# A change to a kernel

A Trainium2 kernel in raw Bass. Each change is traced through the code before it is run; then its result is given, and at the end why.

## The inputs

From the reference program:

~~~python
kernel_name = 'mk_macaron_d2_jaxref_r4_87f14c'
~~~

The reference program's inputs, by name, type and shape:

~~~text
L0_attn_x: float32 [4, 1024, 256]
L0_attn_W_qkv: float32 [768, 256]
L0_attn_W_o: float32 [256, 256]
L0_ffn_W_router: float32 [256, 4]
L0_ffn_W1: float32 [4, 256, 1024]
L0_ffn_b1: float32 [4, 1024]
L0_ffn_Wo: float32 [1024, 256]
L0_ffn_bo: float32 [256]
L0_ffn_ln_gamma: float32 [256]
L0_ffn_ln_beta: float32 [256]
L1_attn_Wqkv: float32 [256, 768]
L1_attn_bqkv: float32 [768]
L1_attn_gamma_q: float32 [256]
L1_attn_beta_q: float32 [256]
L1_attn_gamma_k: float32 [256]
L1_attn_beta_k: float32 [256]
L1_attn_Wo: float32 [256, 256]
L1_attn_bo: float32 [256]
L1_ffn_w_gate: float32 [704, 256]
L1_ffn_w_up: float32 [704, 256]
L1_ffn_w_down: float32 [256, 704]
~~~

## The kernel

This version passes the check below. Parts that the changes do not touch are left out, as marked.

~~~python
from contextlib import ExitStack
import concourse.bass as bass
from concourse import mybir
F32 = mybir.dt.float32
BF16 = mybir.dt.bfloat16
I32 = mybir.dt.int32
U32 = mybir.dt.uint32
ALU = mybir.AluOpType
ACT = mybir.ActivationFunctionType
AX = mybir.AxisListType
P = 128
BATCH, SEQ, D = 4, 1024, 256
TOKENS = BATCH * SEQ
TILES = TOKENS // P
BT = SEQ // P
KD = D // P
HEADS, HD = 16, 16
HG = 4
GROUPS = HEADS // HG
ITS = BATCH * GROUPS
EXPERTS, INNER = 4, 1024
KI = INNER // P
SLOTS = TILES + EXPERTS - 1
FI = 704
KF = -(-FI // P)
BLOCK = 16
LN_EPS = 1e-5
# ... lines 28 to 30 left out
SROWS = HD * len(QROWS)
def pipeline(eng, n, stages, unroll=2, loop=True):
    deepest = max(stage[0] for stage in stages)
    head = -(-(deepest + 2) // unroll) * unroll
    tail = n - n % unroll
    def step(s, static, phase):
        for k, stage, *every in stages:
            p = (phase - k) % unroll
            if (not static or 0 <= s - k < n) and (not every or p % every[0] == 0):
                stage(s - k, p)
    for s in range(min(head, n + deepest)):
        step(s, True, s % unroll)
    if not loop:
        tail = head
    elif tail > head:
        with eng.Fori(head, tail - unroll + 1, unroll) as s:
            for u in range(unroll):
                step(s + u if u else s, False, u)
    for s in range(max(tail, head), n + deepest):
        step(s, True, s % unroll)
def reuse(eng, sem, t, per=1, back=2):
    if not isinstance(t, int) or t >= back:
        eng.wait_ge(sem, (t - back + 1) * per)
class Chain:
    def __init__(self, eng, sem, per, pause=None, tiles=1):
        self.eng, self.sem, self.per, self.pause, self.tiles = eng, sem, per, pause, tiles
    def at(self, t):
        self.base, self.n = t * self.per, 0
        return self
    def done(self, ins):
        self.n += 1
        assert self.n <= self.per * self.tiles
        ins.then_inc(self.sem, 1)
    def link(self, ins):
        self.done(ins)
        self.eng.wait_ge(self.sem, self.base + self.n)
    def end(self):
        assert self.n == self.per * self.tiles, self.n
# ... lines 69 to 71 left out
def take_moments(dve, c, x, stats, moments, eps):
    dve.memset(c.pause, 0.0)
    c.link(dve.bn_stats(stats, x))
    dve.memset(c.pause, 0.0)
    c.link(dve.bn_aggr(moments, stats))
    c.done(dve.tensor_scalar(moments[:, 1:2], moments[:, 1:2], eps, None, ALU.add))
# ... lines 78 to 88 left out
def setup_phase(nc, st, sem):
    made, zeroed = sem("setup_made"), sem("setup_zeroed")
    loaded, filled = st.weights_loaded, st.slots_filled
    with nc.Block() as block:
        @block.sync
        def _(sp):
            x = st.x_in.rearrange("(t p) d -> p t d", p=P)
            for q in range(4):
                sp.dma_start(st.X[:, q * 8:q * 8 + 8, :], x[:, q * 8:q * 8 + 8, :]).then_inc(st.x_loaded[q], 16)
            sp.dma_start(st.w_router[:], st.router_in.rearrange("(k p) e -> p k e", p=P)).then_inc(loaded, 16)
            for row, src in ((st.bo_moe, st.bo_in), (st.gamma, st.gamma_in), (st.beta, st.beta_in)):
                sp.dma_start(row[:], src.partition_broadcast(P)).then_inc(loaded, 16)
            for w, src in ((st.wo_attn, st.wo_attn_in),):
                sp.dma_start(w[:], src.rearrange("(g p) d -> p g d", p=P)).then_inc(loaded, 16)
            sp.dma_start(st.w_qkv[:], st.qkv_in.rearrange("(k p) d -> p k d", p=P)).then_inc(loaded, 16)
# ... lines 104 to 111 stand in the diff
            pool.memset(st.ident_bf[:], 0.0).then_inc(made, 1)
            pool.memset(st.ones[:], 1.0).then_inc(made, 1)
            pool.memset(st.upper[:], 1.0).then_inc(made, 1)
            pool.memset(st.hide_k_after_q[:], 0.0).then_inc(made, 1)
            pool.memset(st.hide_q_before_k[:], 0.0).then_inc(made, 1)
            pool.memset(st.pick_sum[:], 0.0).then_inc(made, 1)
# ... lines 118 to 134 left out
            pool.iota(st.iota_i[:], pattern=[[1, SLOTS]], base=0, channel_multiplier=0).then_inc(made, 1)
# ... lines 136 to 139 left out
        def _(dve):
            dve.memset(st.zeros[:], 0.0).then_inc(zeroed, 1)
def route_phase(nc, st, sem, tag, after_attention):
    normed, turned, evacuated = sem(tag + "normed"), sem(tag + "turned"), sem(tag + "evacuated")
    moment, rooted = sem(tag + "moment"), sem(tag + "rooted")
# ... lines 145 to 147 left out
    counted, sorting, placed, scattered = (sem(tag + n) for n in ("counted", "sorting", "placed", "scattered"))
    x_ready, halved = sem(tag + "x_ready"), sem(tag + "halved")
    MOMENTS = 4 if after_attention else 3
    with ExitStack() as ctx:
        sb = lambda n, s, d=F32: ctx.enter_context(nc.sbuf_tensor(tag + n, s, d))
        ps = lambda n, s, d=F32: ctx.enter_context(nc.psum_tensor(tag + n, s, d))
        xn = [sb(f"xn{i}", [P, D]) for i in (0, 1)]
        stats = [sb(f"stats{i}", [P, 6]) for i in (0, 1)]
        moments = [sb(f"moments{i}", [P, 2]) for i in (0, 1)]
        rstd = [sb(f"rstd{i}", [P, 1]) for i in (0, 1)]
        xnT = [sb(f"xnT{i}", [P, KD, P]) for i in (0, 1)]
# ... lines 159 to 167 left out
        filled = sb("filled", [P, EXPERTS, TILES])
# ... lines 169 to 178 left out
        fp4 = fp4_weights(nc, st, sem, ctx, psA) if after_attention else None
        block = ctx.enter_context(nc.Block())
        @block.sync
        def _(sp):
            if after_attention:
                with sp.Fori(0, BATCH) as b:
                    with sp.Fori(0, BT - 1, 2) as pair:
                        for p in (0, 1):
                            sp.wait_ge(ot_used, b * BT + pair + p + 1)
                            src = st.attn_t[b, :, :, bass.ds((pair + p) * P, P)]
                            sp.dma_start(ot[p][:], src.rearrange("g p q -> p g q")).then_inc(ot_in[p], 16)
# ... lines 190 to 196 left out
        def _(dve):
            chain = Chain(dve, moment, MOMENTS, st.pause[:])
            def measure(t, p):
                c = chain.at(t)
                reuse(dve, rooted, t)
                if not after_attention:
                    dve.wait_ge(x_ready, t + 1)
                else:
                    dve.wait_ge(projected, t + 1)
                    c.link(dve.tensor_tensor(st.X[:, t, :], psA[p][:, 0:D], st.X[:, t, :], ALU.add))
                take_moments(dve, c, st.X[:, t, :], stats[p][:], moments[p][:], LN_EPS)
                c.end()
            def norm(t, p):
                dve.wait_ge(rooted, t + 1)
                reuse(dve, turned, t)
                reuse(dve, kept, t)
                normalize(dve, xn[p][:], st.X[:, t, :], moments[p][:], rstd[p][:]).then_inc(normed, 1)
# ... lines 214 to 220 stand in the diff
            s.link(dve.tensor_tensor(hit[:].rearrange("p e t -> p t e"), logits[:],
                                     best[:].unsqueeze(2).broadcast_to([P, TILES, EXPERTS]), ALU.is_ge))
            s.done(dve.tensor_copy(onehot[:, 0, :], hit[:, 0, :]))
            s.link(dve.tensor_scalar(left[:], hit[:, 0, :], -1.0, 1.0, ALU.mult, ALU.add))
            for e in range(1, EXPERTS):
# ... lines 226 to 230 left out
            s.done(dve.tensor_copy(rank[:].rearrange("p e t -> p (e t)"), psN[:, 0:ET]))
            s.link(dve.tensor_copy(total[:].rearrange("p e t -> p (e t)"), psN[:, ET:2 * ET]))
            for e in range(EXPERTS):
                s.done(dve.tensor_tensor_scan(running[:, e, :], st.ones[:, 0:TILES], total[:, e, :], 0.0,
                                              ALU.mult, ALU.add))
# ... lines 236 to 245 left out
            for e in range(EXPERTS):
                base = rank[:, e, :]
                ins = dve.scalar_tensor_tensor(out=filled[:, e, :], in0=first[:, e:e + 1].broadcast_to([P, TILES]),
# ... lines 249 to 269 left out
        def _(act):
            def evacuate(t, p):
                act.wait_ge(turned, t + 1)
                reuse(act, logit, t)
                act.activation(xnT[p][:].rearrange("p k q -> p (k q)"), psT[p][:, 0:D],
                               ACT.Copy).then_inc(evacuated, 1)
            pipeline(act, TILES, [(0, evacuate)])
            if after_attention:
                fp4.scalar(act)
        @block.gpsimd
        def _(pool):
            def root(t, p):
                pool.wait_ge(moment, MOMENTS * (t + 1))
                reuse(pool, normed, t)
                pool.tensor_tensor(rstd[p][:], moments[p][:, 1:2], st.minus_half[:], ALU.pow).then_inc(rooted, 1)
            def keep(t, p):
                pool.wait_ge(normed, t + 1)
                pool.tensor_copy(XN[:, t, :], xn[p][:]).then_inc(kept, 1)
# ... lines 288 to 294 stand in the diff
            pool.wait_ge(scattered, 16 * TILES)
        @block.tensor
        def _(pe):
            def project(t, p):
                pe.wait_ge(ot_in[p], 8 * (t - p) + 16)
                reuse(pe, moment, t, MOMENTS)
                for g in range(GROUPS):
                    mm = pe.matmul(psA[p][:, 0:D], ot[p][:, g, :], st.wo_attn[:, g, :],
                                   start=g == 0, stop=g == GROUPS - 1)
                mm.then_inc(projected, 1)
                pe.wait_ge(projected, t + 1)
                pe.sem_inc(ot_used, 1)
            def turn(t, p):
                pe.wait_ge(normed, t + 1)
                reuse(pe, evacuated, t)
# ... lines 310 to 312 left out
            def router(t, p):
                pe.wait_ge(evacuated, t + 1)
                reuse(pe, logit_out, t)
                for k in range(KD):
                    mm = pe.matmul(psL[p][:, 0:EXPERTS], xnT[p][:, k, :], st.w_router[:, k, :],
                                   start=k == 0, stop=k == KD - 1)
                mm.then_inc(logit, 1)
            if after_attention:
# ... lines 321 to 328 stand in the diff
            pe.matmul(psN[:, ET:2 * ET], st.ones[:], oh, start=True, stop=True).then_inc(counted, 1)
            if after_attention:
                fp4.tensor(pe)
def expert_phase(nc, st, sem, tag):
    names = ("turned evacuated up biased gelu gturned gevac down out rooted normed scaled").split()
    turned, evacuated, up, biased, gelu, gturned, gevac, down, out, rooted, normed, scaled = (sem(tag + n) for n in names)
    x_in = [sem(tag + f"x_in{i}") for i in (0, 1)]
    r_in = [sem(tag + f"r_in{i}") for i in (0, 1)]
    stored = [sem(tag + f"stored{i}") for i in (0, 1)]
    w_in = sem(tag + "w_in")
    OUT, SCALE = 5, 2
    with ExitStack() as ctx:
        sb = lambda n, s, d=F32: ctx.enter_context(nc.sbuf_tensor(tag + n, s, d))
        ps = lambda n, s, d=F32: ctx.enter_context(nc.psum_tensor(tag + n, s, d))
# ... lines 343 to 351 left out
        stats = [sb(f"stats{i}", [P, 6]) for i in (0, 1)]
        moments = [sb(f"moments{i}", [P, 2]) for i in (0, 1)]
# ... lines 354 to 360 left out
        def _(sp):
            sp.dma_start(w1[:], st.w1_in.rearrange("(k p) i -> p k i", p=P)).then_inc(w_in, 16)
            def load(t, p):
                reuse(sp, turned, t)
                sp.dma_start(xs[p][:], st.sorted_x[bass.ds(t * P, P), :]).then_inc(x_in[p], 16)
            def load_residual(t, p):
                reuse(sp, out, t, OUT)
                sp.dma_start(xr[p][:], st.sorted_x[bass.ds(t * P, P), :]).then_inc(r_in[p], 16)
            def store(t, p):
                sp.wait_ge(scaled, SCALE * (t + 1))
                sp.dma_start(st.sorted_y[bass.ds(t * P, P), :], yo[p][:]).then_inc(stored[p], 16)
            pipeline(sp, SLOTS, [(0, load), (2, load_residual), (5, store)])
            sp.wait_ge(stored[0], 16 * ((SLOTS + 1) // 2))
            sp.wait_ge(stored[1], 16 * (SLOTS // 2))
        @block.tensor
        def _(pe):
            pe.wait_ge(w_in, 16)
            def turn(t, p):
# ... lines 379 to 383 left out
            def up_proj(t, p):
                pe.wait_ge(evacuated, t + 1)
# ... lines 386 to 407 left out
        def _(act):
            def evacuate(t, p):
                act.wait_ge(turned, t + 1)
                reuse(act, up, t)
                act.activation(xsT[p][:].rearrange("p k q -> p (k q)"), psT[p][:, 0:D],
                               ACT.Copy).then_inc(evacuated, 1)
            def activate(t, p):
                act.wait_ge(biased, t + 1)
                reuse(act, gturned, t)
                act.activation(g[p][:], hb[p][:], ACT.Gelu).then_inc(gelu, 1)
            def evacuate_gelu(t, p):
                act.wait_ge(gturned, t + 1)
                reuse(act, down, t)
                act.activation(gT[p][:].rearrange("p k q -> p (k q)"), psG[:], ACT.Copy).then_inc(gevac, 1)
            pipeline(act, SLOTS, [(0, evacuate), (1, activate), (2, evacuate_gelu)])
        @block.vector
        def _(dve):
            chain = Chain(dve, out, OUT, st.pause[:])
            def bias(t, p):
# ... lines 427 to 429 left out
                dve.tensor_tensor(hb[p][:], psH[:], st.b1[:, bass.ds(e * INNER, INNER)], ALU.add).then_inc(biased, 1)
# ... lines 431 to 440 left out
            def norm(t, p):
                dve.wait_ge(rooted, t + 1)
                normalize(dve, y[p][:], y[p][:], moments[p][:], rstd[p][:]).then_inc(normed, 1)
            pipeline(dve, SLOTS, [(1, bias), (3, finish), (4, norm)])
        @block.gpsimd
        def _(pool):
            chain = Chain(pool, scaled, SCALE)
            def root(t, p):
                pool.wait_ge(out, OUT * (t + 1))
                reuse(pool, normed, t)
                pool.tensor_tensor(rstd[p][:], moments[p][:, 1:2], st.minus_half[:], ALU.pow).then_inc(rooted, 1)
            def scale(t, p):
                c = chain.at(t)
                pool.wait_ge(normed, t + 1)
                if not isinstance(t, int) or t >= 2:
                    pool.wait_ge(stored[p], 8 * (t - p))
                c.link(pool.tensor_tensor(yo[p][:], y[p][:], st.gamma[:], ALU.mult))
                c.done(pool.tensor_tensor(yo[p][:], yo[p][:], st.beta[:], ALU.add))
                c.end()
            pipeline(pool, SLOTS, [(0, root), (1, scale)])
class Gather:
    def __init__(self, st, sem, tag, group):
        self.st, self.group, self.arrived = st, group, sem(tag + "arrived")
        self.landed = [sem(tag + f"landed{i}") for i in (0, 1)]
    def start(self, pool, g):
        for t in range(g * self.group, (g + 1) * self.group):
            pool.indirect_dma_start(self.st.gathered[:, t, :], None, self.st.sorted_y[:, :],
                                    bass.IndirectOffsetOnAxis(ap=self.st.slot[:, t:t + 1], axis=0)
                                    ).then_inc(self.landed[g % 2], 16)
    def relay(self, pool, g):
        pool.wait_ge(self.landed[g % 2], 16 * self.group * (g // 2 + 1))
        pool.sem_inc(self.arrived, self.group)
# ... lines 473 to 511 stand in the diff
                reuse(dve, turned, g, G)
                for j in range(G):
                    normalize(dve, xn[p][:, j, :], st.X[:, g * G + j, :], moments[p][:, j, :],
                              rstd[p][:, j:j + 1]).then_inc(normed, 1)
            def take_rest(g, p):
                for c in range(CH):
# ... lines 518 to 545 stand in the diff
                for c in range(CH):
                    sp.wait_ge(cut, g * CH + c + 1)
                    side, half = c // KD, c % KD
# ... lines 549 to 558 stand in the diff
                for j in range(G):
                    pe.wait_ge(normed, g * G + j + 1)
                    if not isinstance(g, int) or g > 0 or j >= 2:
                        pe.wait_ge(evacuated, g * G + j - 1)
                    for k in range(KD):
                        mm = pe.transpose(psT[j % 2][:, k * P:(k + 1) * P], xn[p][:, j, k * P:(k + 1) * P],
                                          st.ident[:])
                    mm.then_inc(turned, 1)
# ... lines 567 to 583 stand in the diff
        @block.scalar
        def _(act):
            def evacuate(g, p):
                reuse(act, v_ready, g, G)
                for j in range(G):
                    act.wait_ge(turned, g * G + j + 1)
# ... lines 590 to 608 stand in the diff
    (scored, reduced, maxed, max_turned, max_out, paired, raised, expd, weighted, o_out, summed, sums_out, inverted,
     scaled, v_set, padded) = (sem(tag + n) for n in names)
    stacked = [sem(tag + f"stacked{i}") for i in (0, 1)]
    max_in = [sem(tag + f"max_in{i}") for i in (0, 1)]
    stored = [sem(tag + f"stored{i}") for i in (0, 1)]
    PARTS = len(QROWS)
# ... lines 615 to 620 left out
    MAX = 4
    with ExitStack() as ctx:
        sb = lambda n, s, d=F32: ctx.enter_context(nc.sbuf_tensor(tag + n, s, d))
        ps = lambda n, s, d=F32: ctx.enter_context(nc.psum_tensor(tag + n, s, d))
# ... lines 625 to 634 left out
        on = [sb(f"on{i}", [P, SEQ]) for i in (0, 1)]
        psS = [ps(f"psS{i}", [P, 512]) for i in (0, 1)]
        psE = [ps(f"psE{i}", [P, SEQ]) for i in (0, 1)]
        psO = ps("psO", [P, SEQ])
# ... lines 639 to 669 left out
        def _(sp):
            def load(it, p):
                for side, stack, rows in ((0, sq, QROWS), (1, sk, KROWS)):
                    for r, part in enumerate(rows):
                        src = st.qk_parts[part, side, bass.ds(it, 1), :, :].rearrange("o (h d) t -> d (o h) t", d=HD)
                        sp.dma_start(stack[p][r * HD:(r + 1) * HD, :, :], src).then_inc(stacked[p], 16)
            def store(it, p):
                sp.wait_ge(scaled, it + 1)
                sp.dma_start(st.attn_t.rearrange("b g p q -> (b g) p q")[bass.ds(it, 1), :, :]
                             .rearrange("o p q -> (o p) q"), on[p][:]).then_inc(stored[p], 16)
            def pair(it, p):
                sp.wait_ge(reduced, (it + 1) * RING)
                n = HG * BT
                for a in (0, 1):
                    dst = sq[p][SROWS + a:SROWS + a + 1, :, :].rearrange("o h (t q) -> o (h t) q", q=P)
                    sp.dma_start(dst, maxT[p][a * n:(a + 1) * n, :]).then_inc(max_in[p], 16)
# ... lines 686 to 700 left out
        def _(pool):
# ... lines 702 to 707 left out
            def set_v(it, p):
                if not isinstance(it, int) or it >= 2:
                    pool.wait_ge(weighted, BT * (it - 1))
                pool.tensor_copy(va[p][:, :, :, 0:HD], st.V[:, it, :, :].rearrange("p k (h d) -> p k h d", d=HD)
                                 ).then_inc(v_set, 1)
            def scale(it, p):
                pool.wait_ge(inverted, INVERT * (it + 1))
                if not isinstance(it, int) or it >= 2:
                    pool.wait_ge(stored[p], 8 * (it - p))
# ... lines 717 to 725 left out
        def _(pe):
# ... lines 727 to 759 left out
            def weigh(it, p, kt, qt):
                if qt == kt:
                    pe.wait_ge(expd, it * BT * HG + HG * (kt + 1))
                    if kt == 0:
                        pe.wait_ge(v_set, 4 + it + 1)
                        if not opening(it):
                            pe.wait_ge(sums_out, it)
                cols = slice(qt * P, (qt + 1) * P)
                for h in range(HG):
                    mm = pe.matmul(psO[32 * h:32 * h + 32, cols], va[p][:, kt, h, :],
                                   PT[(kt * HG + h) % (2 * HG)][:, cols], start=kt == 0 and qt % HG == 0,
                                   stop=kt == qt, skip_group_check=True)
                if qt == BT - 1:
                    mm.then_inc(weighted, 1)
# ... lines 774 to 798 left out
        def _(dve):
            chain = Chain(dve, maxed, MAX)
# ... lines 801 to 847 left out
        def _(act):
            def exps(it, p, kt, heads=range(HG)):
                for h in heads:
                    v = kt * HG + h
                    act.wait_ge(raised, it * BT * HG + v + 1)
                    if h == 0 and (not opening(it) or kt >= 2):
                        act.wait_ge(weighted, it * BT + kt - 1)
                    act.activation(PT[v % (2 * HG)][:, kt * P:], psE[v % 2][:, kt * P:], ACT.Exp,
                                   scale=float(HD) ** -0.5).then_inc(expd, 1)
            def take_out(it, p):
                act.wait_ge(weighted, BT * (it + 1))
                if not opening(it):
                    act.wait_ge(scaled, it)
                act.activation(ou[:], psO[:], ACT.Copy).then_inc(o_out, 1)
            def take_sums(it, p):
# ... lines 863 to 865 left out
                act.activation(sums[:], psO[:], ACT.Copy).then_inc(sums_out, 1)
# ... lines 867 to 882 left out
    c.link(dve.tensor_reduce(scale, x, AX.X, ALU.max, apply_absolute_value=True))
# ... lines 884 to 888 left out
    c.link(dve.scalar_tensor_tensor(out=v, in0=v, scalar=1.0 - 2.0 ** -24, in1=m, op0=ALU.mult, op1=ALU.add))
    return wide(scale)
def fp4_weights(nc, st, sem, ctx, ps):
    loaded, quant, turned, out = (sem("fw_" + n) for n in ("loaded", "quant", "turned", "out"))
    sb = lambda n, s, d=F32: ctx.enter_context(nc.sbuf_tensor("fw_" + n, s, d))
# ... lines 894 to 900 left out
    whole, rest = FI // P, FI % P
# ... lines 902 to 904 left out
        for w, src in ((raw[0], st.w_gate_in), (raw[1], st.w_up_in)):
# ... lines 906 to 908 left out
        for row, src in ((st.lin_bias[:], st.lin_b_in), (st.lin_gamma[:, 0:D], st.lin_gq_in),
                         (st.lin_gamma[:, D:], st.lin_gk_in), (st.lin_beta[:, 0:D], st.lin_bq_in),
                         (st.lin_beta[:, D:], st.lin_bk_in), (st.lin_bo[:], st.lin_bo_in)):
# ... lines 912 to 938 left out
    def scalar(act):
        for n, (i, r, k) in enumerate(pieces):
            act.wait_ge(turned, n + 1)
            if i < 2:
                width = min(P, FI - r * P)
                dst = (st.w_gate, st.w_up)[i][:, k, r * P:r * P + width]
            else:
                width, dst = P, st.w_down[:, k, r * P:(r + 1) * P]
            act.activation(dst, ps[n % 2][:, 0:width], ACT.Copy).then_inc(out, 1)
    parts = Store()
    parts.sync, parts.vector, parts.tensor, parts.scalar = sync, vector, tensor, scalar
    return parts
def fp4_ffn_phase(nc, st, sem, tag, gathers):
# ... lines 952 to 955 left out
    MOMENTS, NORMQ, XD, SIL, HQ, HD2 = 3, 4, 1, 2, 7, 2
    XB, HB = D // BLOCK, FI // BLOCK
    gather, joined = (Gather(st, sem, tag, 2), sem(tag + "joined")) if gathers else (None, None)
    with ExitStack() as ctx:
        sb = lambda n, s, d=F32: ctx.enter_context(nc.sbuf_tensor(tag + n, s, d))
        ps = lambda n, s, d=F32: ctx.enter_context(nc.psum_tensor(tag + n, s, d))
        stats = [sb(f"stats{i}", [P, 2, 6]) for i in (0, 1)]
        moments = [sb(f"moments{i}", [P, 2, 2]) for i in (0, 1)]
# ... lines 964 to 988 left out
        def _(dve):
# ... lines 990 to 994 left out
            def measure(t, p):
                c, i = moment_chain.at(t), p // 2
                reuse(dve, rooted, t, back=4)
                if gathers:
                    dve.wait_ge(gather.arrived, t + 2)
                    pair = st.X[:, bass.ds(t, 2), :]
# ... lines 1001 to 1018 left out
            def add(t, p):
# ... lines 1020 to 1024 left out
        def _(pool):
            x_chain = Chain(pool, xdone, XD, tiles=2)
            h_chain = Chain(pool, hdone, HD2)
            def root(t, p):
# ... lines 1029 to 1060 left out
        def _(act):
            silu_chain = Chain(act, silu, SIL)
            def evacuate(t, p):
# ... lines 1064 to 1073 left out
            def evacuate_h(t, p):
                act.wait_ge(hturned, t + 1)
                reuse(act, down, t)
                act.activation(hqT[p % 2][:].rearrange("p k q -> p (k q)"), psH[:, 0:KF * P], ACT.Copy).then_inc(hevac, 1)
            pipeline(act, TILES, [(5, gate), (7, evacuate_h), (4, evacuate)], unroll=4)
        @block.tensor
        def _(pe):
            pe.wait_ge(padded, 2)
            def turn(t, p):
# ... lines 1083 to 1087 left out
            def gate_up(t, p):
                pe.wait_ge(evacuated, t + 1)
# ... lines 1090 to 1108 left out
def linear_attention_phase(nc, st, sem, tag):
# ... lines 1110 to 1114 left out
    MOMENTS, BIAS, SCALED, AFFINE, KEVAC, MASKED, STATED, DIVIDED, ADDED = 3, 7, 4, 2, 3, 4, 2, 3, 1
    VW = HD + 1
    CW = HEADS // KD * VW
    ROWG = 4
    with ExitStack() as ctx:
        sb = lambda n, s, d=F32: ctx.enter_context(nc.sbuf_tensor(tag + n, s, d))
        ps = lambda n, s, d=F32: ctx.enter_context(nc.psum_tensor(tag + n, s, d))
        two = lambda n, s, d=F32: [sb(f"{n}{i}", s, d) for i in (0, 1)]
        stats, moments, rstd = two("stats", [P, 2, 6]), two("moments", [P, 2, 2]), two("rstd", [P, 2])
        xn, xnT = two("xn", [P, 2, D]), two("xnT", [P, KD, P])
# ... lines 1125 to 1129 left out
        at = two("at", [P, ROWG, 512])
# ... lines 1131 to 1138 left out
        psT, psQ, psW, psO = (ps(n, [P, 512]) for n in ("psT", "psQ", "psW", "psO"))
# ... lines 1140 to 1143 left out
        def _(pool):
# ... lines 1145 to 1155 left out
            for b in range(HEADS // KD):
# ... lines 1157 to 1165 left out
                for c in range(KD):
                    pool.tensor_copy(bdmask[:, c * CW + b * VW:c * CW + b * VW + HD], a).then_inc(preset, 1)
# ... lines 1168 to 1172 left out
                pool.tensor_tensor(e, e, a[:, 0:1], ALU.add).then_inc(preset, 1)
# ... lines 1174 to 1180 left out
            def root(t, p):
                pool.wait_ge(moment, MOMENTS * (t + 2))
# ... lines 1183 to 1186 left out
            def shift(t, p):
                pool.wait_ge(normed, t - p % 2 + 2)
                pool.tensor_tensor(st.X[:, t, :], st.X[:, t, :], st.lin_bo[:], ALU.add).then_inc(shifted, 1)
            def root_qk(t, p):
                pool.wait_ge(biased, BIAS * (t + 1))
# ... lines 1192 to 1203 left out
        def _(dve):
# ... lines 1205 to 1209 left out
            def measure(t, p):
# ... lines 1211 to 1214 left out
            def norm(t, p):
# ... lines 1216 to 1239 left out
            def bias_qkv(t, p):
                c = bias_chain.at(t)
                dve.wait_ge(qkv, t + 1)
# ... lines 1243 to 1250 left out
                for a in (0, 1):
                    ins = dve.bn_stats(stats2[p % 2][:, a, :], qk[p % 2][:, a, :])
                    (c.link if a else c.done)(ins)
                dve.memset(st.pause[:], 0.0)
                for a in (0, 1):
                    ins = dve.bn_aggr(moments2[p % 2][:, a, :], stats2[p % 2][:, a, :])
# ... lines 1257 to 1259 left out
            def divide(t, p):
                c = divide_chain.at(t)
                dve.wait_ge(weighted, t + 1)
# ... lines 1263 to 1274 left out
            def advance(t, p):
                c = state_chain.at(t)
                c.n = 1
                dve.wait_ge(weighted, t + 1)
                dve.wait_ge(stated, STATED * t + 1)
# ... lines 1280 to 1282 left out
            def add(t, p):
                dve.wait_ge(out, t + 1)
                dve.wait_ge(shifted, t + 1)
                dve.tensor_tensor(st.X[:, t, :], psW[:, 0:D], st.X[:, t, :], ALU.add).then_inc(added, 1)
# ... lines 1287 to 1289 left out
        def _(act):
            kevac_chain = Chain(act, kevac, KEVAC)
            act.wait_ge(preset, 1000)
            def evacuate(t, p):
                act.wait_ge(turned, t + 1)
                reuse(act, qkv, t)
                act.activation(xnT[p % 2][:].rearrange("p k q -> p (k q)"), psT[:, 0:D], ACT.Copy).then_inc(evacuated, 1)
# ... lines 1297 to 1309 left out
            def evacuate_y(t, p):
                act.wait_ge(yturned, t + 1)
                reuse(act, out, t)
                act.activation(yT[p % 2][:].rearrange("p k q -> p (k q)"), psT[:, 0:D], ACT.Copy).then_inc(yevac, 1)
            pipeline(act, TILES, [(6, evacuate_ker), (3, evacuate), (8, evacuate_y), (5, square)], unroll=4)
        @block.tensor
        def _(pe):
            pe.wait_ge(preset, 1000)
            def turn(t, p):
                pe.wait_ge(normed, t + 1)
                reuse(pe, kevac, t, KEVAC, back=3)
                if isinstance(t, int) and 1 <= t < 3:
                    pe.wait_ge(evacuated, t)
# ... lines 1323 to 1325 left out
            def pair(t, p):
                pe.wait_ge(kevac, KEVAC * (t + 1))
                reuse(pe, masked, t, MASKED, back=1)
                for c in range(KD):
                    for rg in range(ROWG):
                        rows = slice(32 * rg, 32 * rg + 32)
# ... lines 1332 to 1364 stand in the diff
                    pe.wait_ge(biased, BIAS * (t + 2) + 2)
                for c in range(KD):
                    mm = pe.matmul(psW[:, c * CW:(c + 1) * CW], ker[p % 2][:, 1, c * P:(c + 1) * P],
                                   vv[p][:, c * (HEADS // KD):(c + 1) * (HEADS // KD), :].rearrange("p h w -> p (h w)"),
                                   start=c == 0, stop=True, skip_group_check=True)
                mm.then_inc(update, 1)
            def out_proj(t, p):
                pe.wait_ge(yevac, t + 1)
                pe.wait_ge(biased, BIAS * (min(t + 5, TILES - 1) if isinstance(t, int) else t + 5) + 2)
                if isinstance(t, int) and t + 5 >= TILES:
                    pe.wait_ge(stated, STATED * min(t + 2, TILES - 1) + 1)
                if isinstance(t, int) and t + 3 >= TILES:
                    pe.wait_ge(added, ADDED * t)
                for k in range(KD):
                    mm = pe.matmul(psW[:, 0:D], yT[p % 2][:, k, :], st.lin_wo[:, k, :], start=k == 0, stop=k == KD - 1)
                mm.then_inc(out, 1)
            def turn_y(t, p):
                pe.wait_ge(divided, DIVIDED * (t + 1))
                pe.wait_ge(evacuated, min(t + 6, TILES) if isinstance(t, int) else t + 6)
                if isinstance(t, int) and t + 5 >= TILES:
                    pe.wait_ge(kevac, KEVAC * min(t + 3, TILES))
                if isinstance(t, int) and t + 2 >= TILES:
# ... lines 1387 to 1390 left out
            def turn_ker(t, p):
                pe.wait_ge(squared, t + 1)
                pe.wait_ge(evacuated, min(t + 3, TILES) if isinstance(t, int) else t + 3)
                reuse(pe, yevac, t, back=3)
                for a in (0, 1):
                    for k in range(KD):
# ... lines 1397 to 1404 stand in the diff
    st.router_in = ins["router_in"]
    st.w1_in = ins["w1_in"]
    st.b1_in = ins["b1_in"]
    st.wo_moe_in = ins["wo_moe_in"]
    st.bo_in = ins["bo_in"]
    st.gamma_in = ins["gamma_in"]
    st.beta_in = ins["beta_in"]
    st.qkv_in = ins["qkv_in"]
    st.wo_attn_in = ins["wo_attn_in"]
    st.w_gate_in = ins["w_gate_in"]
    st.w_up_in = ins["w_up_in"]
    st.w_down_in = ins["w_down_in"]
    st.lin_qkv_in = ins["lin_qkv_in"]
    st.lin_b_in = ins["lin_b_in"]
    st.lin_gq_in = ins["lin_gq_in"]
    st.lin_bq_in = ins["lin_bq_in"]
    st.lin_gk_in = ins["lin_gk_in"]
    st.lin_bk_in = ins["lin_bk_in"]
    st.lin_wo_in = ins["lin_wo_in"]
    st.lin_bo_in = ins["lin_bo_in"]
    def run(phase, *args):
        own = []
        def sem(name):
            own.append(nc.alloc_semaphore(name))
            return own[-1]
# ... lines 1430 to 1432 left out
    st.sorted_x = nc.dram_tensor("sorted_x", [SLOTS * P, D], F32, kind="Internal").ap()
    st.sorted_y = nc.dram_tensor("sorted_y", [SLOTS * P, D], F32, kind="Internal").ap()
    st.qk_parts = nc.dram_tensor("qk_parts", [3, 2, ITS, HG * HD, SEQ], BF16, kind="Internal").ap()
    st.attn_t = nc.dram_tensor("attn_t", [BATCH, GROUPS, P, SEQ], F32, kind="Internal").ap()
    with ExitStack() as ctx:
        def sb(name, shape, dt=F32):
            return ctx.enter_context(nc.sbuf_tensor(name, shape, dt))
        st.X = sb("X", [P, TILES, D])
        st.ident = sb("ident", [P, P])
        st.ident_bf = sb("ident_bf", [P, P], BF16)
        st.ones = sb("ones", [P, P])
        st.upper = sb("upper", [P, P])
        st.hide_k_after_q = sb("hide_k_after_q", [P, P], BF16)
        st.hide_q_before_k = sb("hide_q_before_k", [P, P], BF16)
        st.pick_sum = sb("pick_sum", [P, P])
        st.zeros = sb("zeros", [P, D])
        st.minus_half = sb("minus_half", [P, 1])
        st.half = sb("half", [P, 1])
        st.pause = sb("pause", [P, 1])
        st.w_router = sb("w_router", [P, KD, EXPERTS])
        st.slot = sb("slot", [P, TILES], U32)
        st.expert_of = sb("expert_of", [P, SLOTS], I32)
        st.iota_i = sb("iota_i", [P, SLOTS], I32)
        st.iota_f = sb("iota_f", [P, SLOTS])
        st.weights_loaded = nc.alloc_semaphore("weights_loaded")
        st.slots_filled = nc.alloc_semaphore("slots_filled")
        st.x_loaded = [nc.alloc_semaphore(f"x_loaded{q}") for q in range(4)]
        st.bo_moe = sb("bo_moe", [P, D])
        st.gamma = sb("gamma", [P, D])
        st.beta = sb("beta", [P, D])
        st.w_qkv = sb("w_qkv", [P, KD, 3 * D])
        st.wo_attn = sb("wo_attn", [P, GROUPS, D])
        st.wo_moe = sb("wo_moe", [P, KI, D])
        st.b1 = sb("b1", [P, EXPERTS * INNER])
        run(setup_phase)
        with nc.sbuf_tensor("V", [P, ITS, BT, HG * HD], F32) as st.V:
            with nc.sbuf_tensor("gathered", [P, TILES, D], F32) as st.gathered:
# ... lines 1470 to 1473 left out
        st.w_gate = sb("w_gate", [P, KD, FI])
        st.w_up = sb("w_up", [P, KD, FI])
        st.w_down = sb("w_down", [P, KF, D])
        st.lin_w = sb("lin_w", [P, KD, 3 * D])
        st.lin_wo = sb("lin_wo", [P, KD, D])
        st.lin_bias = sb("lin_bias", [P, 3 * D])
        st.lin_gamma = sb("lin_gamma", [P, 2 * D])
        st.lin_beta = sb("lin_beta", [P, 2 * D])
        st.lin_bo = sb("lin_bo", [P, D])
# ... lines 1483 to 1489 left out
def finish_phase(nc, st, sem, out):
    written = sem("written")
    with nc.Block() as block:
        @block.sync
        def _(sp):
            y = out.rearrange("(t p) d -> p t d", p=P)
            for q in range(4):
                sp.dma_start(y[:, q * 8:q * 8 + 8, :], st.X[:, q * 8:q * 8 + 8, :]).then_inc(written, 16)
            sp.wait_ge(written, 16 * 4)
def kernel(**inputs):
# ... lines 1500 to 1531 left out
    ins = {k: nc.dram_tensor(k, v.shape, _mybir.dt.from_np(v.dtype), kind="ExternalInput").ap()
# ... lines 1533 to 1537 left out
~~~

## The check

Each version is built for the chip and then run in the instruction-level simulator with its race detector on. The run must end, and the outputs must be finite and agree with the reference within bounds. A version can fail by a data race, a semaphore race, a deadlock, NaN or inf, wrong values, a read of memory that it has not written, or a refusal by the build. The simulator fills memory that was never written with NaN and refuses most reads of bytes that still belong to an earlier tile.

## Change 1, to the kernel above

~~~diff
--- before.py
+++ after.py
@@ -104,8 +104,8 @@
             sp.dma_start(st.wo_moe[:], st.wo_moe_in.rearrange("(k p) d -> p k d", p=P)).then_inc(loaded, 16)
             sp.dma_start(st.b1[:], st.b1_in.partition_broadcast(P)).then_inc(loaded, 16)
             sp.wait_ge(zeroed, 1)
-            for j in range(SLOTS):
-                sp.dma_start(st.sorted_x[j * P:(j + 1) * P, :], st.zeros[:]).then_inc(filled, 16)
+            sp.dma_start(st.sorted_x.rearrange("(j p) d -> p j d", p=P),
+                         st.zeros[:].unsqueeze(1).broadcast_to([P, SLOTS, D])).then_inc(filled, 16)
         @block.gpsimd
         def _(pool):
             pool.memset(st.ident[:], 0.0).then_inc(made, 1)
@@ -214,7 +214,7 @@
             def take_logits(t, p):
                 dve.wait_ge(logit, t + 1)
                 dve.tensor_copy(logits[:, t, :], psL[p][:, 0:EXPERTS]).then_inc(logit_out, 1)
-            pipeline(dve, TILES, [(0, measure), (1, norm), (4, take_logits)])
+            pipeline(dve, TILES, [(0, measure), (1, norm), (5, take_logits)])
             s = Chain(dve, sorting, 29).at(0)
             dve.wait_ge(logit_out, TILES)
             s.link(dve.tensor_reduce(best[:], logits[:], AX.X, ALU.max))
@@ -288,7 +288,7 @@
             pipeline(pool, TILES, [(0, root), (1, keep)])
             pool.wait_ge(kept, TILES)
             pool.wait_ge(placed, 6)
-            pool.wait_ge(st.slots_filled, 16 * SLOTS)
+            pool.wait_ge(st.slots_filled, 16)
             for t in range(TILES):
                 pool.indirect_dma_start(st.sorted_x[:, :], bass.IndirectOffsetOnAxis(ap=st.slot[:, t:t + 1], axis=0),
                                         XN[:, t, :], None).then_inc(scattered, 16)
@@ -321,8 +321,10 @@
                 pe.sem_inc(ot_used, 2)
             else:
                 pe.wait_ge(st.weights_loaded, 16 * WEIGHT_LOADS)
-            pipeline(pe, TILES, ([(0, project)] if after_attention else []) +
-                     [(1, turn), (2, router)] if after_attention else [(0, turn), (1, router)])
+            if after_attention:
+                pipeline(pe, TILES, [(0, project), (3, router), (2, turn)])
+            else:
+                pipeline(pe, TILES, [(1, router), (0, turn)])
             pe.wait_ge(sorting, 9)
             oh = onehot[:].rearrange("p e t -> p (e t)")
             pe.matmul(psN[:, 0:ET], st.upper[:], oh, start=True, stop=True)
@@ -473,39 +475,46 @@
 def qkv_phase(nc, st, sem, tag):
     names = "moment rooted normed turned evacuated qk high rest cut v v_out".split()
     moment, rooted, normed, turned, evacuated, qk, high, rest, cut, v_ready, v_out = (sem(tag + n) for n in names)
-    stored = [sem(tag + f"stored{i}") for i in (0, 1)]
     G = 4
     NG = TILES // G
     CH = 2 * D // P
+    stored = [sem(tag + f"stored{c}") for c in range(CH)]
     MOMENTS = 4
     gather = Gather(st, sem, tag, G)
     with ExitStack() as ctx:
         sb = lambda n, s, d=F32: ctx.enter_context(nc.sbuf_tensor(tag + n, s, d))
         ps = lambda n, s, d=F32: ctx.enter_context(nc.psum_tensor(tag + n, s, d))
-        stats = [sb(f"stats{i}", [P, 6]) for i in (0, 1)]
+        stats = [sb(f"stats{i}", [P, G, 6]) for i in (0, 1)]
         moments = [sb(f"moments{i}", [P, G, 2]) for i in (0, 1)]
         rstd = [sb(f"rstd{i}", [P, G]) for i in (0, 1)]
         xn = [sb(f"xn{i}", [P, G, D]) for i in (0, 1)]
         xnT = [sb(f"xnT{i}", [P, KD, G * P]) for i in (0, 1)]
-        hi = [sb(f"hi{i}", [P, G * P], BF16) for i in (0, 1)]
-        mid = [sb(f"mid{i}", [P, G * P], BF16) for i in (0, 1)]
-        low = [sb(f"low{i}", [P, G * P], BF16) for i in (0, 1)]
+        hi = [sb(f"hi{i}", [P, G * P], BF16) for i in range(CH)]
+        mid = [sb(f"mid{i}", [P, G * P], BF16) for i in range(CH)]
+        low = [sb(f"low{i}", [P, G * P], BF16) for i in range(CH)]
         remainder = [sb(f"remainder{i}", [P, G * P]) for i in (0, 1)]
         psT = [ps(f"psT{i}", [P, 512]) for i in (0, 1)]
-        psQ = [ps(f"psQ{i}", [P, 512]) for i in (0, 1)]
+        psQ = [ps(f"psQ{i}", [P, 512]) for i in range(CH)]
         psV = [ps(f"psV{i}", [P, 512]) for i in (0, 1)]
         block = ctx.enter_context(nc.Block())
         @block.vector
         def _(dve):
-            chain = Chain(dve, moment, MOMENTS * G, st.pause[:])
+            chain = Chain(dve, moment, MOMENTS, st.pause[:])
             def measure(g, p):
                 c = chain.at(g)
                 dve.wait_ge(gather.arrived, (g + 1) * G)
                 reuse(dve, normed, g, G)
+                tiles = st.X[:, bass.ds(g * G, G), :]
+                c.link(dve.tensor_tensor(tiles, st.gathered[:, bass.ds(g * G, G), :], tiles, ALU.add))
+                dve.memset(c.pause, 0.0)
                 for j in range(G):
-                    t = g * G + j
-                    c.link(dve.tensor_tensor(st.X[:, t, :], st.gathered[:, t, :], st.X[:, t, :], ALU.add))
-                    take_moments(dve, c, st.X[:, t, :], stats[j % 2][:], moments[p][:, j, :], LN_EPS)
+                    ins = dve.bn_stats(stats[p][:, j, :], st.X[:, g * G + j, :])
+                c.link(ins)
+                dve.memset(c.pause, 0.0)
+                for j in range(G):
+                    ins = dve.bn_aggr(moments[p][:, j, :], stats[p][:, j, :])
+                c.link(ins)
+                c.done(dve.tensor_scalar(moments[p][:, :, 1], moments[p][:, :, 1], LN_EPS, None, ALU.add))
                 c.end()
             def norm(g, p):
                 dve.wait_ge(rooted, g + 1)
@@ -518,28 +527,29 @@
                     dve.wait_ge(high, g * CH + c + 1)
                     if not isinstance(g, int) or g > 0 or c >= 2:
                         dve.wait_ge(cut, g * CH + c - 1)
-                        dve.wait_ge(stored[c % 2], 24 * (g * CH + c - c % 2))
-                    dve.tensor_tensor(remainder[c % 2][:], psQ[c % 2][:], hi[c % 2][:],
+                    if not isinstance(g, int) or g > 0:
+                        dve.wait_ge(stored[c], 48 * g)
+                    dve.tensor_tensor(remainder[c % 2][:], psQ[c][:], hi[c][:],
                                       ALU.subtract).then_inc(rest, 1)
                     dve.wait_ge(rest, 2 * (g * CH + c) + 1)
-                    dve.tensor_copy(mid[c % 2][:], remainder[c % 2][:]).then_inc(rest, 1)
-            pipeline(dve, NG, [(0, measure), (1, norm), (2, take_rest)])
+                    dve.tensor_copy(mid[c][:], remainder[c % 2][:]).then_inc(rest, 1)
+            pipeline(dve, NG, [(0, measure), (1, norm), (3, take_rest)])
         @block.gpsimd
         def _(pool):
             def root(g, p):
-                pool.wait_ge(moment, MOMENTS * G * (g + 1))
+                pool.wait_ge(moment, MOMENTS * (g + 1))
                 reuse(pool, normed, g, G)
                 pool.tensor_tensor(rstd[p][:], moments[p][:, :, 1], st.minus_half[:].broadcast_to([P, G]),
                                    ALU.pow).then_inc(rooted, 1)
             def parts(g, p):
                 for c in range(CH):
                     pool.wait_ge(rest, 2 * (g * CH + c + 1))
-                    if not isinstance(g, int) or g > 0 or c >= 2:
-                        pool.wait_ge(stored[c % 2], 24 * (g * CH + c - c % 2))
-                    pool.tensor_tensor(low[c % 2][:], remainder[c % 2][:], mid[c % 2][:],
+                    if not isinstance(g, int) or g > 0:
+                        pool.wait_ge(stored[c], 48 * g)
+                    pool.tensor_tensor(low[c][:], remainder[c % 2][:], mid[c][:],
                                        ALU.subtract).then_inc(cut, 1)
             pipeline(pool, NG, [(0, lambda g, p: gather.start(pool, g)), (1, lambda g, p: gather.relay(pool, g)),
-                                (2, root), (4, parts)], loop=False)
+                                (2, root), (5, parts)], loop=False)
         @block.sync
         def _(sp):
             def store(g, p):
@@ -549,10 +559,10 @@
                     for part, src in enumerate((hi, mid, low)):
                         dst = st.qk_parts[part, side, bass.ds((g - p) * 2 + 2 * half, 2), :,
                                           p * G * P:(p + 1) * G * P]
-                        sp.dma_start(dst.rearrange("a r t -> (a r) t"), src[c % 2][:]).then_inc(stored[c % 2], 16)
+                        sp.dma_start(dst.rearrange("a r t -> (a r) t"), src[c][:]).then_inc(stored[c], 16)
             pipeline(sp, NG, [(0, store)])
             for s in stored:
-                sp.wait_ge(s, 48 * NG * CH // 2)
+                sp.wait_ge(s, 48 * NG)
         @block.tensor
         def _(pe):
             def turn(g, p):
@@ -567,17 +577,16 @@
             def project(g, p):
                 pe.wait_ge(evacuated, (g + 1) * G)
                 for c in range(CH):
-                    if not isinstance(g, int) or g > 0 or c >= 2:
-                        pe.wait_ge(rest, 2 * (g * CH + c - 2) + 1)
+                    if not isinstance(g, int) or g > 0:
+                        pe.wait_ge(rest, 2 * ((g - 1) * CH + c) + 1)
                     for k in range(KD):
-                        mm = pe.matmul(psQ[c % 2][:], st.w_qkv[:, k, c * P:(c + 1) * P], xnT[p][:, k, :],
+                        mm = pe.matmul(psQ[c][:], st.w_qkv[:, k, c * P:(c + 1) * P], xnT[p][:, k, :],
                                        start=k == 0, stop=k == KD - 1)
                     mm.then_inc(qk, 1)
-                for j in range(G):
-                    if not isinstance(g, int) or g > 0 or j >= 2:
-                        pe.wait_ge(v_out, g * G + j - 1)
+                    if not isinstance(g, int) or g > 0 or c >= 2:
+                        pe.wait_ge(v_out, g * G + c - 1)
                     for k in range(KD):
-                        mm = pe.matmul(psV[j % 2][:, 0:D], xnT[p][:, k, j * P:(j + 1) * P],
+                        mm = pe.matmul(psV[c % 2][:, 0:D], xnT[p][:, k, c * P:(c + 1) * P],
                                        st.w_qkv[:, k, 2 * D:3 * D], start=k == 0, stop=k == KD - 1)
                     mm.then_inc(v_ready, 1)
             pipeline(pe, NG, [(0, turn), (1, project)])
@@ -590,19 +599,17 @@
                     act.activation(xnT[p][:, :, j * P:(j + 1) * P],
                                    psT[j % 2][:, 0:D].rearrange("p (k q) -> p k q", k=KD),
                                    ACT.Copy).then_inc(evacuated, 1)
-            def take_high(g, p):
+            def take(g, p):
                 for c in range(CH):
                     act.wait_ge(qk, g * CH + c + 1)
-                    if not isinstance(g, int) or g > 0 or c >= 2:
-                        act.wait_ge(stored[c % 2], 24 * (g * CH + c - c % 2))
-                    act.activation(hi[c % 2][:], psQ[c % 2][:], ACT.Copy).then_inc(high, 1)
-            def take_v(g, p):
-                for j in range(G):
-                    act.wait_ge(v_ready, g * G + j + 1)
-                    act.activation(st.V[:, bass.ds((g - p) * 2, GROUPS), p * G + j, :],
-                                   psV[j % 2][:, 0:D].rearrange("p (g f) -> p g f", g=GROUPS),
+                    if not isinstance(g, int) or g > 0:
+                        act.wait_ge(stored[c], 48 * g)
+                    act.activation(hi[c][:], psQ[c][:], ACT.Copy).then_inc(high, 1)
+                    act.wait_ge(v_ready, g * G + c + 1)
+                    act.activation(st.V[:, bass.ds((g - p) * 2, GROUPS), p * G + c, :],
+                                   psV[c % 2][:, 0:D].rearrange("p (g f) -> p g f", g=GROUPS),
                                    ACT.Copy).then_inc(v_out, 1)
-            pipeline(act, NG, [(0, evacuate), (1, take_high), (1, take_v)])
+            pipeline(act, NG, [(0, evacuate), (1, take)])
 def attention_phase(nc, st, sem, tag):
     names = ("scored reduced maxed max_turned max_out paired raised expd weighted o_out summed sums_out inverted "
              "scaled v_set padded").split()
@@ -1332,33 +1339,44 @@
                         mm = pe.matmul(psA[rg][:, c * 2 * P:(c + 1) * 2 * P], kerT[p % 2][rows, 1, c, :],
                                        halfq[p % 2][rows, c, :, :].rearrange("p e q -> p (e q)"), start=True, stop=True)
                 mm.then_inc(pairs, 1)
-            def project(t, p):
-                pe.wait_ge(evacuated, t + 1)
-                if not isinstance(t, int) or t >= 1:
-                    pe.wait_ge(biased, BIAS * (t - 1) + 1)
-                if not isinstance(t, int) or t >= 3:
-                    pe.wait_ge(stated, STATED * (t - 3) + 1)
-                elif t >= 1:
-                    pe.wait_ge(biased, BIAS * (t - 1) + 2)
-                for k in range(KD):
+            def project_qk(k):
+                def stage(t, p):
+                    if k == 0:
+                        pe.wait_ge(evacuated, t + 1)
+                        if not isinstance(t, int) or t >= 1:
+                            pe.wait_ge(biased, BIAS * (t - 1) + 1)
                     pe.matmul(psQ[:], xnT[p % 2][:, k, :], st.lin_w[:, k, 0:2 * D], start=k == 0, stop=k == KD - 1)
-                for k in range(KD):
-                    mm = pe.matmul(psW[:, 0:D], xnT[p % 2][:, k, :], st.lin_w[:, k, 2 * D:], start=k == 0, stop=k == KD - 1)
-                mm.then_inc(qkv, 1)
-            def weigh(t, p):
-                pe.wait_ge(masked, MASKED * (t + 1))
+                return stage
+            def project_v(k):
+                def stage(t, p):
+                    if k == 0:
+                        if not isinstance(t, int) or t >= 3:
+                            pe.wait_ge(stated, STATED * (t - 3) + 1)
+                        elif t >= 1:
+                            pe.wait_ge(biased, BIAS * (t - 1) + 2)
+                    mm = pe.matmul(psW[:, 0:D], xnT[p % 2][:, k, :], st.lin_w[:, k, 2 * D:], start=k == 0,
+                                   stop=k == KD - 1)
+                    if k == KD - 1:
+                        mm.then_inc(qkv, 1)
+                return stage
+            def weigh_state(t, p):
                 reuse(pe, divided, t, DIVIDED, back=1)
                 reuse(pe, stated, t, STATED, back=1)
                 for c in range(KD):
                     pe.matmul(psO[:, c * CW:(c + 1) * CW], kerT[p % 2][:, 0, c, :], state[:, c * CW:(c + 1) * CW],
                               start=c == 0, stop=False, skip_group_check=True)
-                for rg in range(ROWG):
+            def weigh(rg):
+                def stage(t, p):
+                    pe.wait_ge(masked, MASKED * t + rg + 1)
                     for c in range(KD):
                         for e in (0, 1):
                             h = head_at(rg, c, e)
-                            mm = pe.matmul(psO[:, h * VW:(h + 1) * VW], at[p % 2][:, rg, (2 * c + e) * P:(2 * c + e + 1) * P],
+                            mm = pe.matmul(psO[:, h * VW:(h + 1) * VW],
+                                           at[p % 2][:, rg, (2 * c + e) * P:(2 * c + e + 1) * P],
                                            vv[p][:, h, :], start=False, stop=True, skip_group_check=True)
-                mm.then_inc(weighted, 1)
+                    if rg == ROWG - 1:
+                        mm.then_inc(weighted, 1)
+                return stage
             def updates(t, p):
                 reuse(pe, added, t, ADDED, back=3)
                 if isinstance(t, int) and t < 3:
@@ -1397,8 +1415,10 @@
                         mm = pe.transpose(psT[:, (a * KD + k) * P:(a * KD + k + 1) * P],
                                           ker[p % 2][:, a, k * P:(k + 1) * P], st.ident[:])
                 mm.then_inc(kturned, 1)
-            pipeline(pe, TILES, [(6, turn_ker), (7, updates), (7, pair), (3, turn), (4, project), (8, turn_y),
-                                 (7, weigh), (9, out_proj)], unroll=4)
+            pipeline(pe, TILES, [(6, turn_ker), (7, updates), (7, pair), (3, turn), (7, weigh_state),
+                                 (4, project_qk(0)), (8, turn_y), (7, weigh(0)), (4, project_qk(1)), (7, weigh(1)),
+                                 (4, project_v(0)), (7, weigh(2)), (4, project_v(1)), (7, weigh(3)),
+                                 (9, out_proj)], unroll=4)
 def build(nc, ins, out):
     st = Store()
     st.x_in = ins["x_in"]
~~~

### Trace

1. The hunks in order.
 - Setup: 35 zeroing DMAs into `sorted_x` become one from a broadcast `zeros`; `filled` ends at 16, not 560.
 - Route DVE: `take_logits` moves from stage 4 to 5.
 - Route Pool: the wait on `st.slots_filled` becomes 16.
 - Route PE: order becomes `project`, `router`(3), `turn`(2), or `router`(1), `turn`(0).
 - qkv declarations: `stored`, `hi`, `mid`, `low`, `psQ` become four deep; `stats` is [P, G, 6].
 - qkv `measure`: one add for four tiles, grouped `bn_stats`/`bn_aggr`, 4 counts per group.
 - qkv `take_rest` (stage 3), `parts` (stage 5), `store`: index by `c`; the first two wait on `stored[c]`, `store` increments it.
 - qkv PE `project` and ACT `take`: Q/K and V interleaved.
 - Linear PE: `project` and `weigh` split into single-k and single-`rg` stages, interleaved.

2. Zeroing. The destination `"(j p) d -> p j d"` is [128, 35, 256], and the source is `zeros` with step 0 over j, the same shape. Each destination element is named once; a repeating source is allowed by the Trainium skill's DMA page. There are 128*35 = 4480 row runs, about 280 per engine, below 65,535. `sp.wait_ge(zeroed, 1)` precedes it. One DMA gives 16, and the scatter waits for 16, which is full completion. This closes.

3. Route, after attention. PE step s: project(s), router(s-3), turn(s-2). DVE step s: measure(s), norm(s-1), take_logits(s-5). Could router(r) block on its reader? At PE step r+3 it needs `logit_out` >= r-1, from take_logits(r-2) at DVE step r+3. Before that, measure(r+3) needs project(r+3), which is first in PE step r+3; norm(r+2) needs `turned` >= r+1, from turn(r) at PE step r+2. Both are issued already. With r=2: project(5) precedes router(2), and turn(2) ran at step 4. turn(t) at step t+2 needs norm(t) at DVE step t+1, whose measure(t+1) needs project(t+1). No cycle.

4. Route, first pass. PE step s: router(s-1), turn(s). router(t) needs take_logits(t-2) at DVE step t+3; norm(t+2) before it needs `turned` >= t+1, from turn(t) at PE step t, already issued. turn(t) needs norm(t) at DVE step t+1, behind take_logits(t-5), whose router was at PE step t-4. Buffer parities follow `(phase - k) % unroll`, so `psL[p]` agrees between stages 3 and 5, and 1 and 5.

5. qkv space. PSUM: 2 `psT` + 4 `psQ` + 2 `psV`, each 2 KiB, is exactly 8 banks. SBUF growth is 6 KiB for the bf16 parts plus 144 bytes of `stats`. The printed residents (X, V, gathered 32 KiB each, b1 16, wo_moe 8, w_qkv 6 and others) come near 137 KiB, and the phase near 32 KiB, far under 208 KiB.

6. `measure`. The chain counts add, last `bn_stats`, last `bn_aggr`, `tensor_scalar`: 4, equal to `MOMENTS`, so `end()` holds; Pool waits `MOMENTS * (g + 1)`. Only the fourth `bn_stats` signals; are the first three covered? DVE is strict FIFO by the skill's PSUM page, and the link waits for the last one's completion before any `bn_aggr`. Three later instructions and a memset also separate each early write from its read. The in-place `tensor_scalar` follows the linked `bn_aggr`. `moments[p]` reuse waits `normed` for g-2. `arrived` at (g+1)*G covers all four gathered tiles the combined add reads.

7. Parts and stores. Per (g, c), three DMAs add 48 to `stored[c]`. For g=1, `48 * g` is 48: all of g=0's stores. For g=7 it is 336, and the final wait is 384. Can a later group's increments fill an earlier wait? store(g) needs `cut`, which needs parts(g), which waits 48*g; no mixing. `hi[c]` rewritten by take(g+1) waits for stores behind `cut`, hence behind `rest`, hence behind DVE's read. `psQ[c]` rewritten by project(g) waits `2 * ((g - 1) * CH + c) + 1`: the subtract of (g-1, c); at g=1, c=0 that is 1. `remainder[c % 2]` keeps its `cut` wait.

8. V interleave. With c=2 of g=0, PE waits `v_out` >= 1, from ACT's c=0, which needs only qk 1 and v_ready 1. With g=1, c=0 it waits 3, the V copy of (0, 2), the last reader of `psV[0]`. `xnT` reuse waits the group's last V, issued after its last Q/K matmul. G and CH are both 4.

9. qkv deadlock. Pool step s: start(s), relay(s-1), root(s-2), parts(s-5). take_rest(g) at DVE step g+3 needs, for c=2, cut of (g, 0) from Pool step g+5, where root(g+3) comes first. root(g+3) needs measure(g+3), which is earlier in DVE step g+3. norm(g+2) needs root(g+2), before parts(g-1) in Pool step g+4. Closed. ACT take(g-1) at step g needs `stored` of g-2: parts(g-2) at Pool step g+3 behind root(g+1), needing measure(g+1), norm(g) and take_rest(g-2) in DVE step g+1. norm(g) needs turn(g-2), take_rest(g-2) needs ACT step g-1. Closed. The tail is static steps of the same order.

10. Linear PSUM. psQ's two matmuls are separated only by psT transposes and psO matmuls; psW's two by weigh(2) into psO. Different banks, so no `first_mm` clears another group. weigh_state starts psO once, and the four weigh stages add with `start=False`. Nothing else in the list writes psO between. `weighted` rises at rg 3 only, after everything; `qkv` rises at project_v(1), after all reads of `xnT`.

11. Linear waits. `MASKED * t + rg + 1` reaches 4t+4 at rg 3, as before. Does rg 0 suffice for its slice? The count rises once per rg if masking follows rg order; the mask function is left out. vv[p] is read after a DVE mask count that follows the bias of the same tile. weigh_state reads `state` after `stated` >= 2t and overwrites psO after `divided` >= 3t.

12. Linear deadlock. PE step s now waits, before finishing project(s-4), on divided(s-8), on masked(s-7), and through turn_y. If DVE placed bias_qkv(s-4) ahead of these, it would wait on `qkv` for ever. For `stated`, the old project already needed 2(s-7)+1, which counts all of advance(s-8), so that wait is not new. For `divided` and `masked` the DVE pipeline line is left out, so the order is not shown. divide(s-8) needs only weighted(s-8), from PE step s-1, and pair(s-7) is issued earlier in the PE step, so both can be ready unless a bias stage stands in front. Nothing printed sets that order.

13. ACT against the new order. evacuate(s-3) needs qkv of s-5, PE step s-1. turn_y(s-8) needs evacuated s-2, from turn(s-3), earlier in the same PE step. out_proj(s-9) still follows project_v(1), whose bias it awaits. psW: updates, project_v, out_proj keep their relative order and waits.

14. No printed line shows a fault. The riskiest new access is the four-deep reuse of `hi[c]`, `mid[c]`, `low[c]`, closed by `wait_ge(stored[c], 48 * g)`. The remaining risk is a hang in the linear phase if the unseen DVE order puts bias_qkv before mask or divide. The forecast is a pass, with deadlock the chief alternative.

Verdict before the run: it passes the check (chance of passing: 73 in 100).

### Result

The version passed the check.

## Why change 1 passed

A near version failed with a data race:

~~~text
RaceCondition: Single-core race (core 0)
WRITE(q_hi0) without proper synchronization with prior op READ(q_hi0) that updates q_stored2 to 16, but this WRITE only waited on q_stored2 >= 0 since its last clear or decrement (301 increments before that are not counted). The prior op is SDMA packets on HWDGE queue of SP (qSPDynamicHW) engines 0,1,2,3,4,5,6,7,8,9,10,11,12,13,14,15 (#125 on engine 0).
[cut]
~~~

From that version to this one:

~~~diff
--- before.py
+++ after.py
@@ -560,5 +560,5 @@
                         dst = st.qk_parts[part, side, bass.ds((g - p) * 2 + 2 * half, 2), :,
                                           p * G * P:(p + 1) * G * P]
-                        sp.dma_start(dst.rearrange("a r t -> (a r) t"), src[c % 2][:]).then_inc(stored[c], 16)
+                        sp.dma_start(dst.rearrange("a r t -> (a r) t"), src[c][:]).then_inc(stored[c], 16)
             pipeline(sp, NG, [(0, store)])
             for s in stored:
~~~

One easy place to break was the move from two to four sets of `hi`, `mid` and `low`, because buffer index and semaphore index must change together. Here the store reads `src[c][:]` and increments `stored[c]`. The rewriters of the same buffers (`take`, `take_rest`, `parts`) wait `stored[c]` at `48 * g`: three DMAs of 16 for each earlier group, 48 at g=1 and 336 at g=7.

The near version kept `src[c % 2][:]` while incrementing `stored[c]`. Its c=2 store therefore read `hi0` and signalled `q_stored2`. The message names exactly that: READ of `q_hi0` updating `q_stored2` to 16, the first of the three c=2 DMAs of group 0. The WRITE is likely ACT's `hi[c]` activation at g=1, c=0, which waits on `stored[0]`, so on `q_stored2` only `>= 0`. By the code, that version would also store `hi0` in place of `hi2`; its values were not run to a comparison.

In the kernel before the change, `src[c % 2]` went with `stored[c % 2]`, and that pairing protected the reuse. The rule comes from the message, with the code: a wait, directly or through an engine that has waited, for the full count on the semaphore that this DMA increments orders a write that reuses the DMA's source; here the wait on `stored[0]` did not cover the c=2 store. The DMA page agrees that only the full count shows a DMA finished.

The trace in hindsight. The forecast was right. Step 7 decided it: 48 per group on `stored[c]`, 336 at g=7, 384 at the end.

Step 7 took the pairing of `src[c]` with `stored[c]` as given and never set the two indices side by side, which is where the near version broke. Steps 11 and 12 rested on the left-out DVE mask function and pipeline line; "divide(s-8) needs only weighted(s-8)" also passes over left-out lines of `divide`. The pass settles for the simulator that no deadlock and no reported race follows in the linear phase; it shows nothing about a chip.

To carry over. When a ring of DMA source buffers is deepened and its semaphores are re-indexed, here one for each buffer index, a safe check at every DMA is that the buffer index and the semaphore index are the same, and that each rewriter waits on that semaphore, directly or through an engine that has waited, for the full count.
